# Bidirectional Mamba block followed by a top-one mixture-of-experts feed-forward

A Trainium2 kernel in raw Bass, and a series of changes to it. Each change is traced through the code, then its result is given.

The kernel handles 8 sequences of 512 tokens in two directions, as 16 units of 16 scan steps each, and routes every token to one of 8 experts over 39 tiles. Five Queue objects collect the instructions of PE, ACT, DVE, Pool and the sync engine. Each run() returns a mark made of a semaphore and a count, or None under signal=False; wait() skips a mark that is None and a count the queue has already waited for. The dictionary later maps a step to the functions issued there, in the order at() appended them, and the main loop interleaves them with decay, du_B, scan, times_C and sum_states. Buffers such as zs, xi, hs, Y, FB, GB and UB are reused, and marks kept in t order each reuse.

## The inputs

The reference program's inputs, by name, type and shape:

~~~text
L0_attn_x: float32 [8, 512, 128]
L0_attn_ln_g: float32 [128]
L0_attn_ln_b: float32 [128]
L0_attn_combine_w: float32 [128, 256]
L0_attn_combine_b: float32 [128]
L0_attn_f_in_w: float32 [512, 128]
L0_attn_f_conv_w: float32 [256, 4]
L0_attn_f_conv_b: float32 [256]
L0_attn_f_x_w: float32 [40, 256]
L0_attn_f_dt_w: float32 [256, 8]
L0_attn_f_dt_b: float32 [256]
L0_attn_f_A_log: float32 [256, 16]
L0_attn_f_D: float32 [256]
L0_attn_f_out_w: float32 [128, 256]
L0_attn_b_in_w: float32 [512, 128]
L0_attn_b_conv_w: float32 [256, 4]
L0_attn_b_conv_b: float32 [256]
L0_attn_b_x_w: float32 [40, 256]
L0_attn_b_dt_w: float32 [256, 8]
L0_attn_b_dt_b: float32 [256]
L0_attn_b_A_log: float32 [256, 16]
L0_attn_b_D: float32 [256]
L0_attn_b_out_w: float32 [128, 256]
L0_ffn_router_w: float32 [8, 128]
L0_ffn_gate_w: float32 [8, 352, 128]
L0_ffn_up_w: float32 [8, 352, 128]
L0_ffn_down_w: float32 [8, 128, 352]
~~~

## The kernel

This version passes the check below.

~~~python
from contextlib import ExitStack
import concourse.bass as bass
from concourse import mybir
F32 = mybir.dt.float32
I32 = mybir.dt.int32
U32 = mybir.dt.uint32
ALU = mybir.AluOpType
ACT = mybir.ActivationFunctionType
AX_X = mybir.AxisListType.X
P = 128
NB, L, H = 8, 512, 128
KB = L // P
NBLK = NB * KB
DI, DS, DR, NTAP = 256, 16, 8, 4
NDBC = DR + 2 * DS
G, DD = 4, 32
R = DS // G
J = DI // DD
RH = 2
NSTEP = J * R // RH
UNITS = 2 * NB
E, IF, IFP = 8, 352, 384
NCH = IFP // P
NTILE = NBLK + E - 1
EPS = 1e-5
C_ID, C_TRI, C_SEL, C_IOTA, C_THR, C_NOTFIRST, C_TILE = 0, 128, 256, 288, 296, 328, 584
C_END = C_TILE + NTILE
NCOL = 14
class Flow:
    def __init__(self, sem):
        self.sem, self.value = sem, 0
class Queue:
    def __init__(self, own):
        self.ops, self.own, self.met = [], own, {}
    def wait(self, *marks):
        for mark in marks:
            if mark is None:
                continue
            flow, value = mark
            if self.met.get(id(flow), 0) >= value:
                continue
            self.met[id(flow)] = value
            self.ops.append(lambda e, s=flow.sem, v=value: e.wait_ge(s, v))
    def run(self, fn, signal=True, flow=None, by=1):
        if not signal:
            self.ops.append(fn)
            return None
        flow = flow or self.own
        flow.value += by
        self.ops.append(lambda e: fn(e).then_inc(flow.sem, by))
        return flow, flow.value
    def play(self, e):
        for op in self.ops:
            op(e)
def mamba_moe_kernel(nc, x, in_wT, conv_wT, x_wT, dt_wT, A_log, out_w, comb_wT, comb_b,
                     col_vectors, router_wT, gate_up, down, consts, out):
    ctx = ExitStack()
    with ctx:
        def sb(name, shape, dt=F32):
            return ctx.enter_context(nc.sbuf_tensor(name, shape, dt))
        def flow(name):
            return Flow(ctx.enter_context(nc.semaphore(name)))
        def dram(name, shape, dt=F32):
            return nc.dram_tensor(name, shape, dt, kind="Internal").ap()
        xn_d = dram("xn_scratch", (NBLK * P, H))
        xn2_d = dram("xn2_scratch", (NBLK * P, H))
        base_d = dram("base_scratch", (NBLK * P, H))
        attn_d = dram("attn_scratch", (NBLK * P, H))
        sorted_d = dram("sorted_tokens", (NTILE * P, H))
        ffn_d = dram("sorted_ffn", (NTILE * P, H))
        delta_d = dram("delta_scratch", (2, DD, J, L))
        du_d = dram("du_scratch", (2, DD, J, L))
        dbc_d = dram("dbc_scratch", (2, NDBC, L))
        def by_batch(t, b):
            return t.rearrange("(b k p) h -> b p k h", b=NB, p=P)[b]
        cst = sb("cst", [P, C_END])
        ones = sb("ones", [P, P])
        neg_half = sb("neg_half", [P, KB])
        w_in = sb("w_in", [P, 2, NTAP + 1, DI])
        w_x = sb("w_x", [P, 2, 2, NDBC])
        w_dt = sb("w_dt", [DR, 2, DI])
        diag_D = sb("diag_D", [P, 2, 2, P])
        w_out = sb("w_out", [P, 2, 2, H])
        cols = sb("cols", [P, 16])
        A_sb = sb("A_sb", [P, 2, J, R])
        rw = sb("rw", [P, E])
        comb_bias = sb("comb_bias", [1, H])
        xt = sb("xt", [P, KB, H])
        xn = sb("xn", [P, KB, H])
        xn2 = sb("xn2", [P, KB, H])
        stats = sb("stats", [P, KB, 6])
        moments = sb("moments", [P, KB, 2])
        rstd = sb("rstd", [P, KB])
        rstd2 = sb("rstd2", [P, KB])
        xnT = sb("xnT", [P, L])
        xn2_in = sb("xn2_in", [P, KB, H])
        xpad = sb("xpad", [P, 2, L + 6])
        xi = sb("xi", [P, 2, 2, L])
        tmpA = sb("tmpA", [P, 2, L])
        tmpB = sb("tmpB", [P, 2, L])
        du = tmpB
        zs = sb("zs", [P, 2, 2, L])
        dbc = sb("dbc", [NDBC, L])
        NP = 3
        delta_rep = sb("delta_rep", [P, NP, 2, L])
        du_rep = sb("du_rep", [P, NP, 2, L])
        B_rep = sb("B_rep", [P, 2, R, L])
        C_rep = sb("C_rep", [P, 2, R, L])
        NA, NH, LEAD = 4, 8, 3
        SUM_LAG = 1
        LN_STEPS = 7
        dA = sb("dA", [P, NA, RH * L + 1])
        hs = sb("hs", [P, NH, RH * L])
        yg = sb("yg", [P, 2, 2, L])
        base_in = sb("base_in", [P, KB, H])
        NW = 3
        gu_w = sb("gu_w", [P, NW, 2, IFP])
        dn_w = sb("dn_w", [P, NW, NCH, H])
        xs = sb("xs", [P, 2, H])
        xsT = sb("xsT", [P, 2, P])
        th_f = sb("th_f", [P, 2, IFP])
        act_f = sb("act_f", [P, 2, IFP])
        ys = sb("ys", [P, 2, H])
        fin = (xt, xn)
        attn_in = sb("attn_in", [P, 2, KB, H])
        logits = sb("logits", [P, NBLK, E])
        pos_u = sb("pos_u", [P, NBLK], U32)
        ej_i = sb("ej_i", [P, NTILE], I32)
        small = sb("small", [P, 64])
        def bank(name):
            return ctx.enter_context(nc.psum_tensor(name, [P, 512], F32))
        Y = [bank("y0"), bank("y1")]
        FB = [bank("front0"), bank("front1")]
        MB = bank("mixed")
        GB, UB, TB = bank("gate"), bank("up"), bank("turn")
        pe, act, dve, pool, sp = (Queue(flow("done_" + n)) for n in ("pe", "act", "dve", "pool", "sp"))
        fl = {}
        def dma(dst, src, name, k=0, q=None):
            key = f"dma_{name}{k}"
            if key not in fl:
                fl[key] = flow(key)
            return (q or sp).run(lambda e: e.dma_start(dst, src), flow=fl[key], by=16)
        t = {}
        ident = cst[:, C_ID:C_ID + P]
        tri = cst[:, C_TRI:C_TRI + P]
        sel = cst[:, C_SEL:C_SEL + DD]
        cwb = delta_rep[:, :, :, :].rearrange("p a b c -> p (a b c)")[:, 0:2 * NTAP * DI].rearrange(
            "p (d k c) -> p d k c", d=2, k=NTAP)
        inw_t = du_rep[:, :, :, :].rearrange("p a b c -> p (a b c)")[:, 0:2 * 2 * DI].rearrange(
            "p (d c) -> p d c", d=2)
        outw_t = hs[:, 0, 0:2 * DI].rearrange("p (d c) -> p d c", d=2)
        combw_t = hs[:, 1, 0:2 * H].rearrange("p (d o) -> p d o", d=2)
        t["xt"] = dma(xt[:, :, :], by_batch(x, 0), "xt")
        dma(cwb.rearrange("p d k c -> p (d k c)"), conv_wT.unsqueeze(0).broadcast_to([P, 2 * NTAP * DI]), "wfront")
        dma(inw_t, in_wT, "wfront")
        dma(cols[:, 0:NCOL], col_vectors, "wfront")
        t["cst"] = front_weights_in = dma(cst[:, :], consts, "wfront")
        dma(w_x[:, :, :, :], x_wT, "w", q=act)
        dma(w_dt[:, :, :], dt_wT, "w", q=act)
        dma(A_sb[:, :, :, :], A_log, "w", q=act)
        dma(outw_t, out_w, "w", q=act)
        dma(combw_t, comb_wT, "w", q=act)
        dma(rw[:, :], router_wT, "w", q=act)
        weights_in = dma(comb_bias[:, :], comb_b, "w", q=act)
        def conv_bias(d, h):
            return cols[:, 2 * d + h:2 * d + h + 1]
        def dt_bias(d, h):
            return cols[:, 4 + 2 * d + h:5 + 2 * d + h]
        t["ones"] = dve.run(lambda e: e.memset(ones[:, :], 1.0))
        t["pow"] = dve.run(lambda e: e.memset(neg_half[:, :], -0.5))
        dve.run(lambda e: e.memset(xpad[:, :, 0:NTAP - 1], 0.0), signal=False)
        t["xpad0"] = dve.run(lambda e: e.memset(xpad[:, :, L + NTAP - 1:], 0.0))
        t["dA0"] = dve.run(lambda e: e.memset(dA[:, :, 0:RH * L + 1:L], 0.0))
        t["sorted0"] = pool.run(lambda e: e.memset(act_f[:, :, :], 0.0))
        def prepare_front():
            dve.wait(front_weights_in)
            for d in range(2):
                t["w_in"] = dve.run(lambda e, d=d: e.scalar_tensor_tensor(
                    w_in[:, d, 0:NTAP, :], inw_t[:, d, 0:DI].unsqueeze(1).broadcast_to([P, NTAP, DI]), 0.5,
                    cwb[:, d, :, :], ALU.mult, ALU.mult))
                t["w_in"] = dve.run(lambda e, d=d: e.tensor_scalar(
                    w_in[:, d, NTAP, :], inw_t[:, d, DI:2 * DI], 0.5, None, ALU.mult))
            t["conv_bias"] = dve.run(lambda e: e.tensor_scalar(cols[:, 0:4], cols[:, 0:4], 0.5, None, ALU.mult))
        def prepare_A():
            act.wait(weights_in)
            m = act.run(lambda e: e.activation(A_sb[:, :, :, :], A_sb[:, :, :, :], ACT.Exp))
            act.wait(m)
            t["A"] = act.run(lambda e: e.mul(A_sb[:, :, :, :], A_sb[:, :, :, :], -1.0))
        def prepare_rest():
            dve.wait(front_weights_in)
            for d in range(2):
                for h in range(2):
                    t["diag"] = dve.run(lambda e, d=d, h=h: e.tensor_scalar(
                        diag_D[:, d, h, :], ident, cols[:, 8 + 2 * d + h:9 + 2 * d + h], None, ALU.mult))
            pe.wait(weights_in, t["MB free"])
            for d in range(2):
                for h in range(2):
                    m = pe.run(lambda e, d=d, h=h: e.matmul(
                        MB[:, (2 * d + h) * H:(2 * d + h + 1) * H], outw_t[:, d, h * P:(h + 1) * P],
                        combw_t[:, d, :], start=True, stop=True))
            dve.wait(m)
            t["w_out"] = dve.run(lambda e: e.tensor_copy(
                w_out[:, :, :, :].rearrange("p d h o -> p (d h o)"), MB[:, :]))
            t["MB free"] = t["staging"] = t["w_out"]
        def moments_of(src, mark, r):
            dve.wait(mark)
            for k in range(KB):
                s = dve.run(lambda e, k=k: e.bn_stats(stats[:, k, :], src[:, k, :]))
            dve.wait(s)
            for k in range(KB):
                m = dve.run(lambda e, k=k: e.bn_aggr(moments[:, k, :], stats[:, k, :]))
            pool.wait(m, t["pow"])
            v = pool.run(lambda e: e.tensor_scalar(r[:, :], moments[:, :, 1], EPS, None, ALU.add))
            pool.wait(v)
            return pool.run(lambda e: e.tensor_tensor(r[:, :], r[:, :], neg_half[:, :], ALU.pow))
        def normalize(dst, src, r):
            for k in range(KB):
                m = dve.run(lambda e, k=k: e.tensor_scalar(
                    dst[:, k, :], src[:, k, :], moments[:, k, 0:1], r[:, k:k + 1], ALU.subtract, ALU.mult))
            return m
        def ln_load(c):
            sp.wait(t.get("xt free"))
            t["xt"] = dma(xt[:, :, :], by_batch(x, c), "xt")
        def ln_first(c):
            t["rstd"] = moments_of(xt, t["xt"], rstd)
        def ln_second(c):
            dve.wait(t["rstd"], t.get("xn stored"), t.get("xn read"))
            t["xn"] = normalize(xn, xt, rstd)
            t["rstd2"] = moments_of(xn, t["xn"], rstd2)
            pool.wait(t["xn"])
            t["base"] = pool.run(lambda e: e.tensor_tensor(xt[:, :, :], xt[:, :, :], xn[:, :, :], ALU.add))
            sp.wait(t["xn"])
            t["xn stored"] = dma(by_batch(xn_d, c), xn[:, :, :], "xnout")
            sp.wait(t["base"])
            t["xt free"] = dma(by_batch(base_d, c), xt[:, :, :], "baseout")
            t["base stored", c] = t["xt free"]
            pe.wait(t["xn"], t["cst"], t.get("TB free"))
            for k in range(KB):
                m = pe.run(lambda e, k=k: e.transpose(TB[:, k * P:(k + 1) * P], xn[:, k, :], ident))
            t["xn read"] = m
            act.wait(m, t.get("logits mm"))
            t["xnT"] = act.run(lambda e: e.copy(xnT[:, :], TB[:, :]))
        def ln_third(c):
            dve.wait(t["rstd2"], t.get("xn2 stored"), t.get("xn2 turned"))
            m = normalize(xn2, xn, rstd2)
            t["xn read"] = m
            sp.wait(m)
            t["xn2 stored"] = dma(by_batch(xn2_d, c), xn2[:, :, :], "xn2out")
            t["xn2 in dram", c] = t["xn2 stored"]
            t["xn2"] = m
            pe.wait(t["xnT"], weights_in)
            for k in range(KB):
                m = pe.run(lambda e, k=k: e.matmul(TB[:, k * E:(k + 1) * E], xnT[:, k * P:(k + 1) * P], rw[:, :],
                                                   start=True, stop=True))
            t["logits mm"] = m
            act.wait(m)
            t["TB free"] = act.run(lambda e: e.copy(
                logits[:, c * KB:(c + 1) * KB, :].rearrange("p k e -> p (k e)"), TB[:, 0:KB * E]))
            t["logits"] = t["TB free"]
        def batch_load(b):
            sp.wait(t["xn2 in dram", b], t.get("xn2_in free"))
            t["xn2_in"] = dma(xn2_in[:, :, :], by_batch(xn2_d, b), "xn2in")
        def batch_turn(b):
            src = xn2_in if b else xn2
            pe.wait(t["xn2_in"] if b else t["xn2"], t["cst"], t.get(("FB free", 0)))
            for k in range(KB):
                m = pe.run(lambda e, k=k: e.transpose(FB[0][:, k * P:(k + 1) * P], src[:, k, :], ident))
            t["xn2_in free" if b else "xn2 turned"] = m
            act.wait(m, t["xpad0"], front_weights_in, t.get(("in proj", 2 * b - 3)))
            t["xpad", b] = act.run(lambda e: e.activation(
                xpad[:, b % 2, 3:3 + L], FB[0][:, :], ACT.Identity, scale=cols[:, 12:13], bias=cols[:, 13:14]))
            t["FB free", 0] = t["xpad", b]
        def in_proj(v, h, part=None):
            b, d = divmod(v, 2)
            pe.wait(t["xpad", b], t["w_in"], t.get(("FB free", 1 - h)))
            for k in range(NTAP) if part is None else range(2 * part, 2 * part + 2):
                at = k if d == 0 else 2 * (NTAP - 1) - k
                m = pe.run(lambda e, k=k, at=at: e.matmul(
                    FB[1 - h][:, :], w_in[:, d, k, h * P:(h + 1) * P], xpad[:, b % 2, at:at + L],
                    start=(k == 0), stop=(k == NTAP - 1)), signal=k == NTAP - 1)
            t["in", v, h] = m
        def z_proj(v, h):
            b, d = divmod(v, 2)
            pe.wait(t["FB free", 1 - h])
            t["z", v, h] = pe.run(lambda e: e.matmul(
                FB[1 - h][:, :], w_in[:, d, NTAP, h * P:(h + 1) * P], xpad[:, b % 2, 3:3 + L],
                start=True, stop=True))
            t["in proj", v] = t["z", v, h]
        def xi_act(v, h):
            act.wait(t["in", v, h], t["conv_bias"], t.get(("du stored", v - 1, h)))
            act.run(lambda e: e.activation(tmpA[:, h, :], FB[1 - h][:, :], ACT.Identity,
                                           bias=conv_bias(v % 2, h)), signal=False)
            t["th", v, h] = act.run(lambda e: e.activation(tmpB[:, h, :], FB[1 - h][:, :], ACT.Tanh,
                                                           bias=conv_bias(v % 2, h)))
            t["FB free", 1 - h] = t["th", v, h]
        def xi_mul(v, h):
            dve.wait(t["th", v, h], t.get(("D mm", v - 2)), t.get(("du made", v - 2)))
            t["xi", v, h] = dve.run(lambda e: e.scalar_tensor_tensor(
                xi[:, v % 2, h, :], tmpB[:, h, :], 1.0, tmpA[:, h, :], ALU.add, ALU.mult))
        def z_act(v, h):
            act.wait(t["z", v, h], t["xi", v, h])
            t["thz", v, h] = act.run(lambda e: e.activation(tmpB[:, h, :], FB[1 - h][:, :], ACT.Tanh))
        def z_mul(v, h):
            dve.wait(t["thz", v, h], t.get(("gated", 2 * (v - 2) + h)))
            t["zs", v, h] = dve.run(lambda e: e.scalar_tensor_tensor(
                zs[:, v % 2, h, :], tmpB[:, h, :], 1.0, FB[1 - h][:, :], ALU.add, ALU.mult))
            t["FB free", 1 - h] = t["zs", v, h]
        def x_proj(v):
            d = v % 2
            pe.wait(t["xi", v, 0], t["xi", v, 1], weights_in, t.get("MB free"))
            for h in range(2):
                m = pe.run(lambda e, h=h: e.matmul(MB[0:NDBC, :], w_x[:, d, h, :], xi[:, v % 2, h, :],
                                                   start=(h == 0), stop=(h == 1)), signal=h == 1)
            t["dbc mm"] = m
        def dbc_out(v):
            act.wait(t["dbc mm"], t.get("dbc stored"), t.get(("dt", v - 1, 1)))
            t["dbc"] = act.run(lambda e: e.copy(dbc[:, :], MB[0:NDBC, :]))
            t["MB free"] = t["dbc"]
            sp.wait(t["dbc"], t.get(("BC", v - 2)))
            t["dbc stored"] = dma(dbc_d[v % 2], dbc[:, :], "dbcout")
        def dt_proj(v):
            d = v % 2
            pe.wait(t["dbc"])
            for h in range(2):
                pe.wait(t["FB free", 1 - h])
                t["dt", v, h] = pe.run(lambda e, h=h: e.matmul(
                    FB[1 - h][:, :], w_dt[:, d, h * P:(h + 1) * P], dbc[0:DR, :], start=True, stop=True))
        def softplus(v):
            for h in range(2):
                act.wait(t["dt", v, h], t["xi", v, h], t["zs", v, h])
                act.run(lambda e, h=h: e.activation(tmpA[:, h, :], FB[1 - h][:, :], ACT.Relu,
                                                    bias=dt_bias(v % 2, h)), signal=False)
                m = t["FB free", 1 - h] = act.run(lambda e, h=h: e.activation(
                    tmpB[:, h, :], FB[1 - h][:, :], ACT.Abs, bias=dt_bias(v % 2, h)))
            act.wait(m)
            m = act.run(lambda e: e.activation(tmpB[:, :, :], tmpB[:, :, :], ACT.Exp, scale=-1.0))
            act.wait(m)
            for h in range(2):
                t["log", v, h] = act.run(lambda e, h=h: e.activation(tmpB[:, h, :], tmpB[:, h, :], ACT.Ln, bias=1.0))
        def BC_load(v):
            k = v % 2
            sp.wait(t["dbc stored"], t.get(("mult", v - 2, NSTEP - 1)), t.get(("C mult", v - 2, NSTEP - 1)))
            for dst, row in ((B_rep, DR), (C_rep, DR + DS)):
                t["BC", v] = dma(dst[:, k, :, :].rearrange("p r t -> p (r t)"),
                                 dbc_d[k, row:row + DS, :].rearrange("(g r) t -> g (r t)", g=G)
                                 .unsqueeze(1).broadcast_to([G, DD, R * L]), "bc", k)
        def delta_out(v, eng=None):
            eng, k = eng or pool, v % 2
            for h in range(2):
                eng.wait(t["log", v, h])
                t["delta", v, h] = eng.run(lambda e, h=h: e.tensor_tensor(
                    tmpA[:, h, :], tmpA[:, h, :], tmpB[:, h, :], ALU.add))
                eng.wait(t["delta", v, h], t["xi", v, h])
                t["du made", v] = eng.run(lambda e, h=h: e.tensor_tensor(
                    du[:, h, :], tmpA[:, h, :], xi[:, k, h, :], ALU.mult))
                sp.wait(t["delta", v, h], t.get(("pair", 4 * (v - 2) + 3)))
                dma(delta_d[k].rearrange("e j t -> j e t")[4 * h:4 * h + 4], tmpA[:, h, :], "dout", h)
                sp.wait(t["du made", v])
                t["du stored", v, h] = dma(
                    du_d[k].rearrange("e j t -> j e t")[4 * h:4 * h + 4], du[:, h, :], "dout", h)
        def pair_load(v, p):
            k, q = v % 2, 4 * v + p
            sp.wait(t["du stored", v, p // 2], t.get(("pair used", q - NP)), t["w_in"])
            for dst, src in ((delta_rep, delta_d), (du_rep, du_d)):
                t["pair", q] = dma(dst[:, q % NP, :, :].rearrange("p j t -> p (j t)"),
                                   src[k, :, 2 * p:2 * p + 2, :].rearrange("e j t -> e (j t)")
                                   .unsqueeze(0).broadcast_to([G, DD, 2 * L]), "pair", q % NP)
        def place(s):
            return s // 4, (s // 2) % 2, s % 2
        def decay(u, s):
            p, rh, jj = place(s)
            m, q, d = NSTEP * u + s, 4 * u + p, u % 2
            act.wait(t["pair", q], t["A"], t["dA0"], t.get(("scan", m - NA)))
            src = delta_rep[:, q % NP, jj, 1:L] if d == 0 else delta_rep[:, q % NP, jj, 0:L - 1]
            for r in range(RH):
                i = act.run(lambda e, r=r: e.activation(
                    dA[:, m % NA, r * L + 1:(r + 1) * L], src, ACT.Exp,
                    scale=A_sb[:, d, 2 * p + jj, RH * rh + r:RH * rh + r + 1]), signal=r == RH - 1)
            t["decay", m] = i
        def du_B(u, s):
            p, rh, jj = place(s)
            m, q = NSTEP * u + s, 4 * u + p
            dve.wait(t["pair", q], t["BC", u], t.get(("y mm", m - NH)), t["staging"])
            t["mult", m] = dve.run(lambda e: e.tensor_tensor(
                hs[:, m % NH, :].rearrange("p (r t) -> p r t", r=RH),
                du_rep[:, q % NP, jj, :].unsqueeze(1).broadcast_to([P, RH, L]),
                B_rep[:, u % 2, RH * rh:RH * rh + RH, :], ALU.mult))
            t["mult", u, s] = t["mult", m]
            t["du read", q] = t["mult", m]
        def scan(u, s):
            m, d, n = NSTEP * u + s, u % 2, RH * L
            dve.wait(t["mult", m], t["decay", m])
            a = dA[:, m % NA, 0:n] if d == 0 else dA[:, m % NA, 1:n + 1][:, ::-1]
            b = hs[:, m % NH, :] if d == 0 else hs[:, m % NH, :][:, ::-1]
            t["scan", m] = dve.run(lambda e: e.tensor_tensor_scan(b, a, b, 0.0, ALU.mult, ALU.add))
            t["pair used", 4 * u + s // 4] = t["scan", m]
        def times_C(u, s):
            p, rh, jj = place(s)
            m = NSTEP * u + s
            pool.wait(t["scan", m], t["BC", u])
            t["C mult", m] = pool.run(lambda e: e.tensor_tensor(
                hs[:, m % NH, :], hs[:, m % NH, :],
                C_rep[:, u % 2, RH * rh:RH * rh + RH, :].rearrange("p r t -> p (r t)"), ALU.mult))
            t["C mult", u, s] = t["C mult", m]
        def skip_mm(u, h):
            i = 2 * u + h
            pe.wait(t["xi", u, h], t["diag"], t.get(("gated", i - 2)))
            t["D mm", u] = pe.run(lambda e: e.matmul(Y[i % 2][:, :], diag_D[:, u % 2, h, :], xi[:, u % 2, h, :],
                                                     start=True, stop=False, skip_group_check=True))
        def sum_states(u, s):
            p, rh, jj = place(s)
            m, h = NSTEP * u + s, (2 * p) // 4
            pe.wait(t["C mult", m - 1], t["C mult", m])
            for r in range(RH):
                for w in range(2):
                    c = (2 * p + w) % 4
                    i = pe.run(lambda e, r=r, w=w, c=c: e.matmul(
                        Y[h][c * DD:(c + 1) * DD, :], sel, hs[:, (m - 1 + w) % NH, r * L:(r + 1) * L],
                        start=False, stop=(rh == 1 and r == RH - 1), skip_group_check=True),
                        signal=(r == RH - 1 and w == 1))
            t["y mm", m] = t["y mm", m - 1] = i
        def gate(u, h):
            m = NSTEP * u + 8 * h + 7
            dve.wait(t["y mm", m], t["zs", u, h], t.get(("out mm", u // 2 - 1)))
            t["gated", 2 * u + h] = dve.run(lambda e: e.tensor_tensor(
                yg[:, u % 2, h, :], Y[h][:, :], zs[:, u % 2, h, :], ALU.mult))
        def base_load(b):
            sp.wait(t["base stored", b], t.get("attn stored"))
            t["base in"] = dma(base_in[:, :, :], by_batch(base_d, b), "basein")
        def out_mm(b, k):
            pe.wait(t["gated", 4 * b + 1], t["gated", 4 * b + 3], t["w_out"], t["ones"], t["MB free"])
            for i in range(4):
                pe.run(lambda e, i=i: e.matmul(
                    MB[:, k * H:(k + 1) * H], yg[:, i // 2, i % 2, k * P:(k + 1) * P],
                    w_out[:, i // 2, i % 2, :], start=(i == 0), stop=False), signal=False)
            m = pe.run(lambda e: e.matmul(MB[:, k * H:(k + 1) * H], ones[0:1, :], comb_bias[:, :],
                                          start=False, stop=True))
            t["out mm", b] = m
        def out_add(b):
            dve.wait(t["out mm", b], t["base in"])
            m = dve.run(lambda e: e.tensor_tensor(base_in[:, :, :].rearrange("p k h -> p (k h)"), MB[:, :],
                                                  base_in[:, :, :].rearrange("p k h -> p (k h)"), ALU.add))
            t["MB free"] = m
            sp.wait(m)
            t["attn stored"] = t["attn stored", b] = dma(by_batch(attn_d, b), base_in[:, :, :], "attnout")
        def scratch(i, n=NBLK * E):
            return gu_w[:, i // 3, :, :].rearrange("p a b -> p (a b)")[:, (i % 3) * 256:(i % 3) * 256 + n]
        def clear_sorted():
            sp.wait(t["sorted0"])
            flat = sorted_d.rearrange("(n p) h -> p n h", p=P)
            for n in range(0, NTILE, KB):
                w = min(KB, NTILE - n)
                t["sorted clear"] = dma(flat[:, n:n + w, :],
                                         act_f[:, :, :].rearrange("p a c -> p (a c)")[:, 0:w * H].rearrange(
                                             "p (n h) -> p n h", h=H), "clear")
        def route():
            one, val, pref, cnt, cum, tmp = (scratch(i) for i in range(6))
            ke = "p (k e) -> p k e"
            iota = cst[:, C_IOTA:C_IOTA + E].unsqueeze(1).broadcast_to([P, NBLK, E])
            best, low = small[:, 0:32], small[:, 32:64]
            def step(fn, *marks):
                dve.wait(*marks)
                m = dve.run(fn)
                dve.wait(m)
                return m
            step(lambda e: e.tensor_reduce(best, logits[:, :, :], AX_X, ALU.max), t["logits"], t["cst"])
            step(lambda e: e.tensor_tensor(val.rearrange(ke, e=E), logits[:, :, :],
                                           best.unsqueeze(2).broadcast_to([P, NBLK, E]), ALU.is_ge))
            step(lambda e: e.scalar_tensor_tensor(val.rearrange(ke, e=E), val.rearrange(ke, e=E), -float(E), iota,
                                                  ALU.mult, ALU.add))
            step(lambda e: e.tensor_reduce(low, val.rearrange(ke, e=E), AX_X, ALU.min))
            m = step(lambda e: e.tensor_tensor(one.rearrange("p (e k) -> p k e", e=E), val.rearrange(ke, e=E),
                                               low.unsqueeze(2).broadcast_to([P, NBLK, E]), ALU.is_equal))
            pe.wait(m, t["ones"], t["TB free"])
            pe.run(lambda e: e.matmul(TB[:, 0:256], tri, one, start=True, stop=True), signal=False)
            m = pe.run(lambda e: e.matmul(TB[:, 256:512], ones[:, :], one, start=True, stop=True))
            step(lambda e: e.tensor_copy(cnt, TB[:, 256:512]), m)
            t["TB free"] = step(lambda e: e.tensor_copy(pref, TB[:, 0:256]))
            step(lambda e: e.tensor_tensor_scan(cum, cst[:, C_NOTFIRST:C_NOTFIRST + 256], cnt, 0.0,
                                                ALU.mult, ALU.add))
            step(lambda e: e.tensor_tensor(pref, pref, cum, ALU.add))
            step(lambda e: e.tensor_tensor(pref, pref, cnt, ALU.subtract))
            total = cum.rearrange("p (e k) -> p e k", e=E)[:, :, NBLK - 1:NBLK].broadcast_to([P, E, NBLK])
            thr = cst[:, C_THR:C_THR + NBLK].unsqueeze(1).broadcast_to([P, E, NBLK])
            step(lambda e: e.tensor_tensor(tmp.rearrange("p (e k) -> p e k", e=E), total, thr, ALU.is_gt))
            ntile, end, first = small[:, 0:E], small[:, E:2 * E], small[:, 2 * E:3 * E]
            step(lambda e: e.tensor_reduce(ntile, tmp.rearrange("p (e k) -> p e k", e=E), AX_X, ALU.add))
            step(lambda e: e.tensor_tensor_scan(end, ones[:, 0:E], ntile, 0.0, ALU.mult, ALU.add), t["ones"])
            step(lambda e: e.tensor_tensor(first, end, ntile, ALU.subtract))
            step(lambda e: e.scalar_tensor_tensor(
                pref.rearrange("p (e k) -> p e k", e=E), first.unsqueeze(2).broadcast_to([P, E, NBLK]), float(P),
                pref.rearrange("p (e k) -> p e k", e=E), ALU.mult, ALU.add))
            step(lambda e: e.tensor_tensor(pref, pref, one, ALU.mult))
            step(lambda e: e.tensor_reduce(low, pref.rearrange("p (e k) -> p k e", e=E), AX_X, ALU.add))
            t["pos"] = step(lambda e: e.tensor_copy(pos_u[:, :], low))
            te = scratch(6, NTILE * E)
            step(lambda e: e.tensor_tensor(
                te.rearrange("p (n e) -> p n e", e=E), end.unsqueeze(1).broadcast_to([P, NTILE, E]),
                cst[:, C_TILE:C_TILE + NTILE].unsqueeze(2).broadcast_to([P, NTILE, E]), ALU.is_le))
            step(lambda e: e.tensor_reduce(tmp[:, 0:NTILE], te.rearrange("p (n e) -> p n e", e=E), AX_X, ALU.add))
            t["tile expert"] = step(lambda e: e.tensor_scalar(ej_i[:, :], tmp[:, 0:NTILE], float(E - 1), None,
                                                              ALU.min))
        def scatter(c):
            sp.wait(t["xn stored"], t.get(("scattered", c - 2)))
            src = attn_in[:, c % 2, :, :]
            got = dma(src, by_batch(xn_d, c), "regather", c % 2)
            pool.wait(got, t["pos"], t["sorted clear"])
            for k in range(KB):
                if ("scatter", c % 2) not in fl:
                    fl["scatter", c % 2] = flow(f"dma_scatter{c % 2}")
                t["scattered", c] = pool.run(lambda e, k=k: e.indirect_dma_start(
                    out=sorted_d, out_offset=bass.IndirectOffsetOnAxis(
                        ap=pos_u[:, c * KB + k:c * KB + k + 1], axis=0),
                    in_=src[:, k, :], in_offset=None), flow=fl["scatter", c % 2], by=16)
        def expert_load(n):
            w = n % NW
            sp.wait(t["scattered", NB - 2], t["scattered", NB - 1], t["tile expert"], t.get(("down mm", n - NW)),
                    t.get(("turn xs", n - 2)))
            t["xs", n] = dma(xs[:, n % 2, :], sorted_d[n * P:(n + 1) * P, :], "xs", n % 2)
            def load(e, dst, src):
                ex = e.value_load(ej_i[0:1, n:n + 1], min_val=0, max_val=E - 1)
                return e.dma_start(dst, src[bass.ds(ex, 1)].rearrange("a p c -> p (a c)"))
            for dst, src in ((gu_w[:, w, :, :].rearrange("p a c -> p (a c)"), gate_up),
                             (dn_w[:, w, :, :].rearrange("p a c -> p (a c)"), down)):
                key = f"dma_experts{w}"
                if key not in fl:
                    fl[key] = flow(key)
                t["weights", n] = sp.run(lambda e, dst=dst, src=src: load(e, dst, src), flow=fl[key], by=16)
        def expert_turn(n):
            pe.wait(t["xs", n], t["TB free"])
            t["turn xs", n] = pe.run(lambda e: e.transpose(TB[:, 0:P], xs[:, n % 2, :], ident))
        def expert_xT(n):
            act.wait(t["turn xs", n], t.get(("up mm", n - 2)))
            t["xsT", n] = act.run(lambda e: e.copy(xsT[:, n % 2, :], TB[:, 0:P]))
            t["TB free"] = t["xsT", n]
        def expert_up(n):
            w = n % NW
            pe.wait(t["xsT", n], t["weights", n], t.get(("acted", n - 1)))
            for a, dst in ((0, GB), (1, UB)):
                for c in range(NCH):
                    m = pe.run(lambda e, a=a, c=c, dst=dst: e.matmul(
                        dst[:, c * P:(c + 1) * P], gu_w[:, w, a, c * P:(c + 1) * P], xsT[:, n % 2, :],
                        start=True, stop=True), signal=c == NCH - 1)
                if a == 0:
                    t["gate mm", n] = m
            t["up mm", n] = m
        def expert_tanh(n):
            act.wait(t["gate mm", n], t.get(("acted", n - 2)))
            t["th_f", n] = act.run(lambda e: e.activation(th_f[:, n % 2, :], GB[:, 0:IFP], ACT.Tanh, scale=0.5))
        def expert_act(n):
            dve.wait(t["th_f", n], t.get(("down mm", n - 2)), t["sorted clear"])
            m = dve.run(lambda e: e.scalar_tensor_tensor(th_f[:, n % 2, :], th_f[:, n % 2, :], 1.0, GB[:, 0:IFP],
                                                         ALU.add, ALU.mult))
            dve.wait(m, t["up mm", n])
            t["acted", n] = dve.run(lambda e: e.scalar_tensor_tensor(
                act_f[:, n % 2, :], th_f[:, n % 2, :], 0.5, UB[:, 0:IFP], ALU.mult, ALU.mult))
        def expert_down(n):
            w = n % NW
            pe.wait(t["acted", n], t["TB free"])
            for c in range(NCH):
                m = pe.run(lambda e, c=c: e.matmul(TB[:, 0:H], act_f[:, n % 2, c * P:(c + 1) * P], dn_w[:, w, c, :],
                                                   start=(c == 0), stop=(c == NCH - 1)), signal=c == NCH - 1)
            t["down mm", n] = m
        def expert_out(n):
            act.wait(t["down mm", n], t.get(("ys stored", n - 2)))
            t["TB free"] = act.run(lambda e: e.copy(ys[:, n % 2, :], TB[:, 0:H]))
            sp.wait(t["TB free"])
            t["ys stored", n] = dma(ffn_d[n * P:(n + 1) * P, :], ys[:, n % 2, :], "ysout", n % 2)
        def gather(b):
            k2 = b % 2
            pool.wait(t["ys stored", NTILE - 2], t["ys stored", NTILE - 1], t.get(("out stored", b - 2)),
                      t["xt free"], t["xn stored"], t["xn read"])
            if ("gather", k2) not in fl:
                fl["gather", k2] = flow(f"dma_gather{k2}")
            for k in range(KB):
                t["gathered", b] = pool.run(lambda e, k=k: e.indirect_dma_start(
                    out=fin[k2][:, k, :], out_offset=None, in_=ffn_d,
                    in_offset=bass.IndirectOffsetOnAxis(ap=pos_u[:, b * KB + k:b * KB + k + 1], axis=0)),
                    flow=fl["gather", k2], by=16)
        def final_load(b):
            k2 = b % 2
            sp.wait(t["attn stored", b], t.get(("out stored", b - 2)), t["scattered", NB - 2 + k2])
            t["attn in", b] = dma(attn_in[:, k2, :, :], by_batch(attn_d, b), "attnin", k2)
        def final(b):
            k2 = b % 2
            dve.wait(t["attn in", b], t["gathered", b])
            m = dve.run(lambda e: e.tensor_tensor(fin[k2][:, :, :], fin[k2][:, :, :], attn_in[:, k2, :, :], ALU.add))
            sp.wait(m)
            t["out stored", b] = dma(by_batch(out, b), fin[k2][:, :, :], "out", k2)
        later = {}
        def at(step, fn, *a):
            later.setdefault(step, []).append((fn, a))
        def front(v, s0=None):
            plan = [(-8, batch_turn, v // 2)] if v % 2 == 0 else []
            plan += [(-7, in_proj, v, 0, 0), (-6, in_proj, v, 0, 1), (-5, in_proj, v, 1, 0), (-4, in_proj, v, 1, 1),
                     (-4, xi_act, v, 0), (-2, xi_act, v, 1), (-2, xi_mul, v, 0), (0, xi_mul, v, 1),
                     (-2, z_proj, v, 0), (0, z_proj, v, 1), (0, z_act, v, 0), (2, z_act, v, 1),
                     (1, x_proj, v), (2, z_mul, v, 0), (3, z_mul, v, 1), (3, dbc_out, v),
                     (4, dt_proj, v), (5, BC_load, v), (6, softplus, v), (8, delta_out, v),
                     (10, pair_load, v, 0), (12, pair_load, v, 1)]
            for k, fn, *a in sorted(plan, key=lambda x: x[0]):
                if s0 is None:
                    fn(*a, *([dve] if fn is delta_out else []))
                else:
                    at(max(0, s0 + k), fn, *a)
        ln_first(0)
        ln_second(0)
        prepare_front()
        ln_third(0)
        prepare_A()
        front(0)
        prepare_rest()
        clear_sorted()
        for c in range(1, NB):
            s0 = LN_STEPS * (c - 1) - 2
            at(max(0, s0), ln_load, c)
            at(s0 + 3, ln_first, c)
            at(s0 + 5, ln_second, c)
            at(s0 + 7, ln_third, c)
        for u in range(UNITS):
            s0 = NSTEP * u
            at(s0, pair_load, u, 2)
            at(s0 + 4, pair_load, u, 3)
            if u + 1 < UNITS:
                front(u + 1, s0)
                if u % 2 == 0 and u + 2 < UNITS:
                    at(s0 + 6, batch_load, (u + 2) // 2)
            at(s0 + 12, gate, u, 0)
            at(s0 + NSTEP + 3, gate, u, 1)
            if u % 2 == 1:
                at(s0 + NSTEP - 2, base_load, u // 2)
                for k in range(KB):
                    at(s0 + NSTEP + 5 + k, out_mm, u // 2, k)
                at(s0 + NSTEP + 10, out_add, u // 2)
        r0 = LN_STEPS * (NB - 1) + 2
        at(r0, route)
        for c in range(NB):
            at(r0 + 2 + 2 * c, scatter, c)
        f0, gap = r0 + 20, 3
        for n in range(NTILE):
            s0 = f0 + gap * n
            for k, fn in ((0, expert_load), (3, expert_turn), (4, expert_xT), (5, expert_up), (6, expert_tanh),
                          (8, expert_act), (9, expert_down), (9, expert_out)):
                at(s0 + k, fn, n)
        g0 = f0 + gap * NTILE + 10
        last = UNITS * NSTEP
        for b in range(NB):
            s0 = max(g0 + 4 * b, NSTEP * (2 * b + 2) + 12)
            at(s0, gather, b)
            at(s0, final_load, b)
            at(s0 + 5, final, b)
        for m in range(LEAD):
            decay(0, m)
        du_B(0, 0)
        m = 0
        while m < last + SUM_LAG or any(k >= m for k in later):
            if m + LEAD < last:
                decay(*divmod(m + LEAD, NSTEP))
            for fn, a in later.get(m, ()):
                fn(*a)
            if m < last:
                u, s = divmod(m, NSTEP)
                if m + 1 < last:
                    du_B(*divmod(m + 1, NSTEP))
                scan(u, s)
                times_C(u, s)
            if m >= SUM_LAG and (m - SUM_LAG) % 2 and m - SUM_LAG < last:
                u, s = divmod(m - SUM_LAG, NSTEP)
                if s % 8 == 1:
                    skip_mm(u, s // 8)
                sum_states(u, s)
            m += 1
        for name, f in list(fl.items()):
            sp.wait((f, f.value))
        block = ctx.enter_context(nc.Block())
        @block.sync
        def _(e):
            sp.play(e)
        @block.tensor
        def _(e):
            pe.play(e)
        @block.scalar
        def _(e):
            act.play(e)
        @block.vector
        def _(e):
            dve.play(e)
        @block.gpsimd
        def _(e):
            pool.play(e)
def shape_constants():
    import numpy as np
    c = np.zeros((P, C_END), np.float32)
    c[:, C_ID:C_ID + P] = np.eye(P)
    c[:, C_TRI:C_TRI + P] = np.triu(np.ones((P, P)), 1)
    c[:, C_SEL:C_SEL + DD] = np.tile(np.eye(DD), (G, 1))
    c[:, C_IOTA:C_IOTA + E] = np.arange(E)
    c[:, C_THR:C_THR + NBLK] = P * np.arange(NBLK)
    c[:, C_NOTFIRST:C_NOTFIRST + E * NBLK] = np.tile(np.arange(NBLK) > 0, E)
    c[:, C_TILE:C_TILE + NTILE] = np.arange(NTILE)
    return c
def kernel(**inputs):
    import numpy as np
    import concourse.bacc as bacc
    from concourse.bass_utils import run_bass_kernel_spmd
    a = {k: np.asarray(v) for k, v in inputs.items()}
    def both(name, lay):
        return np.ascontiguousarray(np.stack([lay(a[f"L0_attn_{d}_{name}"]) for d in "fb"]))
    def halves(v):
        return v.reshape(2, P).T
    gate_up = np.zeros((E, P, 2, IFP), np.float32)
    gate_up[:, :, 0, :IF] = a["L0_ffn_gate_w"].transpose(0, 2, 1)
    gate_up[:, :, 1, :IF] = a["L0_ffn_up_w"].transpose(0, 2, 1)
    down = np.zeros((E, IFP, H), np.float32)
    down[:, :IF] = a["L0_ffn_down_w"].transpose(0, 2, 1)
    arrays = {
        "x": a["L0_attn_x"].reshape(NBLK * P, H),
        "in_wT": both("in_w", lambda w: w.T).transpose(1, 0, 2),
        "conv_wT": both("conv_w", lambda w: w.T).reshape(2 * NTAP * DI),
        "x_wT": both("x_w", lambda w: w.T.reshape(2, P, NDBC).transpose(1, 0, 2)).transpose(1, 0, 2, 3),
        "dt_wT": both("dt_w", lambda w: w.T).transpose(1, 0, 2),
        "A_log": both("A_log", lambda w: w.reshape(J, DD, G, R).transpose(2, 1, 0, 3).reshape(P, J, R))
        .transpose(1, 0, 2, 3),
        "out_w": both("out_w", lambda w: w).transpose(1, 0, 2),
        "comb_wT": a["L0_attn_combine_w"].T.reshape(2, P, H).transpose(1, 0, 2),
        "comb_b": a["L0_attn_combine_b"].reshape(1, H),
        "col_vectors": np.concatenate(
            [both(n, halves).transpose(1, 0, 2).reshape(P, 4) for n in ("conv_b", "dt_b", "D")]
            + [a["L0_attn_ln_g"].reshape(P, 1), a["L0_attn_ln_b"].reshape(P, 1)], axis=1),
        "router_wT": a["L0_ffn_router_w"].T,
        "gate_up": gate_up.reshape(E, P, 2 * IFP),
        "down": down.reshape(E, NCH, P, H).transpose(0, 2, 1, 3).reshape(E, P, NCH * H),
        "consts": shape_constants(),
    }
    nc = bacc.Bacc("TRN2", target_bir_lowering=False, num_devices=1)
    fed, args = {}, []
    for name, v in arrays.items():
        v = np.ascontiguousarray(v)
        fed["in_" + name] = v
        args.append(nc.dram_tensor("in_" + name, v.shape, mybir.dt.from_np(v.dtype), kind="ExternalInput").ap())
    out = nc.dram_tensor("out_0", (NBLK * P, H), F32, kind="ExternalOutput").ap()
    mamba_moe_kernel(nc, *args, out)
    r = run_bass_kernel_spmd(nc, [fed], core_ids=[0])
    return r.results[0]["out_0"].reshape(NB, L, H)
~~~

## The check

Each version is built for the chip and then run in the instruction-level simulator with its race detector on. The run must end, and the outputs must be finite and agree with the reference within bounds. A version can fail by a data race (a PSUM bank conflict among them), a semaphore race, a deadlock, NaN or inf, wrong values, a read of memory that it has not written, or a refusal by the build. The simulator fills memory that was never written with NaN and refuses most reads of bytes that still belong to an earlier tile.

## Change 1, to the kernel above

~~~diff
--- before.py
+++ after.py
@@ -107,7 +107,7 @@
         B_rep = sb("B_rep", [P, 2, R, L])
         C_rep = sb("C_rep", [P, 2, R, L])
         NA, NH, LEAD = 4, 8, 3
-        SUM_LAG = 1
+        SUM_LAG = 2
         LN_STEPS = 7
         dA = sb("dA", [P, NA, RH * L + 1])
         hs = sb("hs", [P, NH, RH * L])
@@ -301,7 +301,7 @@
             act.wait(t["z", v, h], t["xi", v, h])
             t["thz", v, h] = act.run(lambda e: e.activation(tmpB[:, h, :], FB[1 - h][:, :], ACT.Tanh))
         def z_mul(v, h):
-            dve.wait(t["thz", v, h], t.get(("gated", 2 * (v - 2) + h)))
+            dve.wait(t["thz", v, h])
             t["zs", v, h] = dve.run(lambda e: e.scalar_tensor_tensor(
                 zs[:, v % 2, h, :], tmpB[:, h, :], 1.0, FB[1 - h][:, :], ALU.add, ALU.mult))
             t["FB free", 1 - h] = t["zs", v, h]
@@ -625,7 +625,7 @@
                 front(u + 1, s0)
                 if u % 2 == 0 and u + 2 < UNITS:
                     at(s0 + 6, batch_load, (u + 2) // 2)
-            at(s0 + 12, gate, u, 0)
+            at(s0 + 13, gate, u, 0)
             at(s0 + NSTEP + 3, gate, u, 1)
             if u % 2 == 1:
                 at(s0 + NSTEP - 2, base_load, u // 2)
@@ -639,7 +639,7 @@
         f0, gap = r0 + 20, 3
         for n in range(NTILE):
             s0 = f0 + gap * n
-            for k, fn in ((0, expert_load), (3, expert_turn), (4, expert_xT), (5, expert_up), (6, expert_tanh),
+            for k, fn in ((0, expert_load), (3, expert_turn), (4, expert_xT), (4, expert_up), (6, expert_tanh),
                           (8, expert_act), (9, expert_down), (9, expert_out)):
                 at(s0 + k, fn, n)
         g0 = f0 + gap * NTILE + 10
~~~

SUM_LAG becomes 2, z_mul waits only on t["thz", v, h], gate(u, 0) moves from s0 + 12 to s0 + 13, and expert_up moves from offset 5 to offset 4. Two things are to be checked: whether gate(v - 2, h) reads its zs slot before z_mul(v, h) overwrites it, and whether ("acted", n - 1) is recorded in t before expert_up(n) looks it up to guard GB and UB.

`z_mul(2, 1)` writes `zs[:, 0, 1, :]`, the slot that `gate(0, 1)` multiplies into yg. Both fall in step 19: `at(s0 + NSTEP + 3, gate, u, 1)` gives 0 + 16 + 3, and `(3, z_mul, v, 1)` under `front(2, 16)` gives 16 + 3. The loop appends u = 0 before u = 1, so the gate stands ahead on the dve queue. The one wait between them is `t["thz", 2, 1]`, recorded in step 18, before that gate is queued, so no count behind it includes the gate. The Trainium skill's VectorE page measures same-engine hazards as read after write; here the race detector's demand for a semaphore behind the read goes unmet.

`expert_up(1)` falls in step 71 + 3 + 4 = 78 and `expert_act(0)` in 71 + 8 = 79. `t.get(("acted", n - 1))` therefore returns None, and nothing holds PE off GB and UB while DVE reads them. This second fault stands 59 steps later, so the race on zs is met first.

Verdict: it fails with a data race.

Result: the version failed with a data race.

~~~text
RaceCondition: Single-core race (core 0)
WRITE(zs) without proper synchronization with prior op READ(zs) which is DVE instruction #167, but this WRITE is only synchronized with DVE instructions through #159.
Prior Instruction I-5703 : DVE TensorTensor wait:S[done_pe]>=69 out=[dt.float32@yg_set+512:[[2048, 128], [1, 512]]] in=[dt.float32@y1_set:[[512, 128], [1, 512]], dt.float32@zs_set+512:[[2048, 128], [1, 512]]] op=AluOpType.mult  update:S[done_dve]++1
[cut]
~~~

## Change 2, to the kernel above

~~~diff
--- before.py
+++ after.py
@@ -301,7 +301,7 @@
             act.wait(t["z", v, h], t["xi", v, h])
             t["thz", v, h] = act.run(lambda e: e.activation(tmpB[:, h, :], FB[1 - h][:, :], ACT.Tanh))
         def z_mul(v, h):
-            dve.wait(t["thz", v, h], t.get(("gated", 2 * (v - 2) + h)))
+            dve.wait(t["thz", v, h])
             t["zs", v, h] = dve.run(lambda e: e.scalar_tensor_tensor(
                 zs[:, v % 2, h, :], tmpB[:, h, :], 1.0, FB[1 - h][:, :], ALU.add, ALU.mult))
             t["FB free", 1 - h] = t["zs", v, h]
~~~

z_mul drops its wait on the ("gated", 2 * (v - 2) + h) mark and keeps only the wait on t["thz", v, h]. Two things are to be checked: whether gate(v - 2, h) stands ahead of z_mul(v, h) in the dve queue and finishes reading zs before the overwrite, and whether every other dve wait that Queue.met merged with the dropped one is still enforced.

`gate(v - 2, 0)` is issued at 16(v - 2) + 12 and `z_mul(v, 0)` at 16(v - 2) + 18. Between them `scan` waits on `t["mult", m]` marks recorded after that gate, so half 0 is ordered. For half 1, `gate(0, 1)` falls in step 0 + 16 + 3 and `z_mul(2, 1)` in step 16 + 3. The u = 0 entry is appended first, so the gate is ahead in the queue.

`Queue.met` rises only when a wait is emitted. Without the dropped wait, `scan` in step 19 still meets `t["mult", 19]` above the stored count and emits its own wait, so the merged waits survive.

What is left between the two is `t["thz", 2, 1]`. `z_act(2, 1)` recorded it in step 18, when `gate(0, 1)` had not been queued; the newest DVE work it vouches for is `scan` 17, through `decay` 21. The write to `zs[:, 0, 1, :]` thus follows the gate's read by queue order alone, with no semaphore between them: a data race under the detector.

Verdict: it fails with a data race.

Result: the version failed with a data race.

~~~text
RaceCondition: Single-core race (core 0)
WRITE(zs) without proper synchronization with prior op READ(zs) which is DVE instruction #167, but this WRITE is only synchronized with DVE instructions through #159.
Prior Instruction I-5697 : DVE TensorTensor wait:S[done_pe]>=64 out=[dt.float32@yg_set+512:[[2048, 128], [1, 512]]] in=[dt.float32@y1_set:[[512, 128], [1, 512]], dt.float32@zs_set+512:[[2048, 128], [1, 512]]] op=AluOpType.mult  update:S[done_dve]++1
[cut]
~~~

## Change 3, to the kernel above

~~~diff
--- before.py
+++ after.py
@@ -639,7 +639,7 @@
         f0, gap = r0 + 20, 3
         for n in range(NTILE):
             s0 = f0 + gap * n
-            for k, fn in ((0, expert_load), (3, expert_turn), (4, expert_xT), (5, expert_up), (6, expert_tanh),
+            for k, fn in ((0, expert_load), (3, expert_turn), (4, expert_xT), (4, expert_up), (6, expert_tanh),
                           (8, expert_act), (9, expert_down), (9, expert_out)):
                 at(s0 + k, fn, n)
         g0 = f0 + gap * NTILE + 10
~~~

The change schedules expert_up(n) at offset 4 instead of 5, in the same step as expert_xT(n). Two things are to be checked: whether expert_xT(n) records t["xsT", n] before expert_up(n) waits on it, and whether ("acted", n - 1) is recorded in t before expert_up(n) looks it up to guard its writes to GB and UB.

Both `expert_xT(n)` and `expert_up(n)` fall in step f0 + 3n + 4. The tuple `(4, expert_xT)` comes first, so `t["xsT", n]` is recorded before `expert_up(n)` waits on it; `t["weights", n]` dates from offset 0. The first place holds.

`expert_act(n - 1)` is issued at f0 + 3(n - 1) + 8 = f0 + 3n + 5, one step after `expert_up(n)`. With r0 = 51 and f0 = 71, `expert_up(1)` is queued in step 78 and `expert_act(0)` in step 79. `t.get(("acted", n - 1))` returns None, and `Queue.wait` skips None. The wait on `t["xsT", 1]` covers ACT's read of GB in `expert_tanh(0)`, which is earlier on ACT, but covers nothing of `expert_act(0)`.

So PE may write tile 1's products into `GB[:, 0:128]` while DVE reads `GB[:, 0:IFP]` for tile 0, in one bank over all 128 partitions. The Trainium skill's PSUM page says that such an overlap is not arbitrated and raises a collision. The two accesses race.

Verdict: it fails with a data race.

Result: the version failed with a data race.

~~~text
PsumBankConflict: PSUM bank conflict (core 0): PE WRITE(gate) and the earlier DVE READ(gate) both use PSUM bank 5, partitions 0-31, and nothing orders them: the earlier instruction is DVE instruction #428 and engine PE is only synchronized with DVE instructions through #424. Two engines may not access one 2048-byte PSUM bank within the same 32-partition quadrant at the same time, reads included and whether or not their bytes overlap (here partitions 0-127 on DVE and 0-127 on PE): the bank is one single-ported RAM per partition and the hardware does not arbitrate. On trn2 the NEFF runs to completion and NRT reports TRAINIUM_NC_ERROR_TYPE_PSUM_COLLISION (NRT_EXEC_COMPLETED_WITH_ERR, code 1004), a colliding read can return corrupted data and a colliding Activation or DVE write is mostly dropped; measured for every pairing of a PE write, an Activation read or write and a DVE read or write in one block, clean across quadrants and across banks. Order the two with a semaphore wait, or put them on different banks. (neuron-cc's scheduler fences such pairs, in a pass concourse does not run; Tile serializes the accesses to each PSUM bank.)
[cut]
~~~

## Change 4, to the kernel above

~~~diff
--- before.py
+++ after.py
@@ -107,7 +107,8 @@
         B_rep = sb("B_rep", [P, 2, R, L])
         C_rep = sb("C_rep", [P, 2, R, L])
         NA, NH, LEAD = 4, 8, 3
-        SUM_LAG = 1
+        SUM_LAG = 2
+        LATE = 2
         LN_STEPS = 7
         dA = sb("dA", [P, NA, RH * L + 1])
         hs = sb("hs", [P, NH, RH * L])
~~~

The change raises SUM_LAG from 1 to 2, so that sum_states is issued one step later, and defines a constant LATE = 2. Two things are to be checked: whether each "y mm" mark is recorded before du_B looks it up to reuse an hs slot and before gate reads Y, and whether the main loop still issues skip_mm and sum_states for every pair of steps, the last included.

`sum_states` for an odd index i is now issued in step i + 2 and records "y mm" for i and i - 1. `du_B(m)` is issued in step m - 1 and looks up `("y mm", m - NH)` with NH = 8; that mark dates from step m - 5 or earlier, so each hs slot is guarded. `gate(u, 0)` in step 16u + 12 needs index 16u + 7, recorded in step 16u + 9. `gate(u, 1)` in step 16u + 19 needs index 16u + 15, recorded in step 16u + 17.

The test `(m - SUM_LAG) % 2` still picks odd indices, and `m < last + SUM_LAG` admits steps up to 257, where index 255 is issued. All 128 pairs are summed.

`skip_mm(u, 0)` moves to step 16u + 3 and `skip_mm(u, 1)` to 16u + 11, after the gates of unit u - 1 in steps 16u - 4 and 16u + 3. `xi_mul(u + 2, 0)` looks up `("D mm", u)` in step 16u + 14, three steps after it is recorded. `LATE = 2` only binds a name.

Verdict: it passes the check.

Result: the version passed the check.
